# A change to a kernel

A Trainium2 kernel in raw Bass. Each change is traced through the code before it is run; then its result is given, and at the end why.

## The inputs

The reference program's inputs, by name, type and shape:

~~~text
L0_attn_x: float32 [2, 2048, 256]
L0_attn_norm_w: float32 [256]
L0_attn_in_proj_w: float32 [1024, 256]
L0_attn_conv_w: float32 [512, 4]
L0_attn_conv_b: float32 [512]
L0_attn_x_proj_w: float32 [48, 512]
L0_attn_dt_proj_w: float32 [512, 16]
L0_attn_dt_proj_b: float32 [512]
L0_attn_A_log: float32 [512, 16]
L0_attn_D: float32 [512]
L0_attn_out_proj_w: float32 [256, 512]
L0_ffn_w1_w: float32 [1024, 256]
L0_ffn_w1_s: float32 [1024]
L0_ffn_w2_w: float32 [1024, 256]
L0_ffn_w2_s: float32 [1024]
L0_ffn_h1_w: float32 [1024, 1024]
L0_ffn_h1_s: float32 [1024]
L0_ffn_h2_w: float32 [1024, 1024]
L0_ffn_h2_s: float32 [1024]
L0_ffn_w3_w: float32 [256, 1024]
L0_ffn_w3_s: float32 [256]
~~~

## The kernel

This version passes the check below. Parts that the changes do not touch are left out, as marked.

~~~python
from contextlib import ExitStack
import concourse.bass as bass
from concourse import mybir
ALU = mybir.AluOpType
ACT = mybir.ActivationFunctionType
AX = mybir.AxisListType
F32 = mybir.dt.float32
F32R = mybir.dt.float32r
I32 = mybir.dt.int32
P = 128
T = 256
TT = T // P
# ... lines 13 to 15 left out
class Steps:
    def __init__(self, sem, names):
        self.sem, self.names = sem, list(names)
        self.per_chunk = len(self.names)
    def at(self, chunk, name):
        return chunk * self.per_chunk + (2 * self.per_chunk + self.names.index(name) + 1)
    def piece(self, chunk, index):
        return chunk * (16 * self.per_chunk) + index * 16 + (2 * self.per_chunk + 1) * 16
def build(nc, x, in_proj, x_proj, dt_proj, out_proj, w1, w2, h1, h2, w3, cols, w3_s, out):
    B, L, DM = x.shape
    R, DI = dt_proj.shape
    N = (x_proj.shape[1] - R) // 2
    HID = w1.shape[1]
    CONV = 4
    DT, KM, HM = DI // P, DM // P, HID // P
# ... lines 31 to 33 left out
    at, col_at = 0, {}
# ... lines 35 to 42 left out
    with ctx:
        def sb(name, shape, dt=F32):
            return ctx.enter_context(nc.sbuf_tensor(name, shape, dt))
        def pb(name, shape):
            return ctx.enter_context(nc.psum_tensor(name, shape, F32))
        def sem(name):
            return ctx.enter_context(nc.semaphore(name))
        w_in = sb("w_in", [P, KM, 2 * DI])
        AT_DT, AT_C = 2 * 32, 3 * 32
# ... lines 52 to 63 left out
        ident = sb("ident", [P, P])
# ... lines 65 to 67 left out
        u_ext = sb("u_ext", [P, DT, CONV - 1 + T])
        with ExitStack() as until_last:
            uc, z, delta, X = ([until_last.enter_context(nc.sbuf_tensor(f"{k}0", [P, DT, T], F32))]
                               for k in ("uc", "z", "delta", "X"))
        last_set = [sb(f"last{i}", [P, DT, T], F32R) for i in range(4)]
        for k, tiles in zip(("uc", "z", "delta", "X"), (uc, z, delta, X)):
# ... lines 74 to 78 left out
        hT = e_sp[:, 2:4, :]
        dtx = xdbl[AT_DT:AT_DT + R, :]
        dtx_and_one = xdbl[AT_DT:AT_DT + R + 1, :]
        one_row = ident[0:XC, AT_DT + R:AT_DT + R + 1]
        all_stats = sb("stats", [P, 3, TT, 6])
# ... lines 84 to 91 left out
        S = [sb(f"S{i}", [P, DT, T]) for i in range(3)]
# ... lines 93 to 97 left out
        first_decay = sb("first_decay", [P, N, DT])
# ... lines 99 to 105 left out
        Rw = sb("Rw", [P, HM, T])
        Ghi = sb("Ghi", [P, HM, T], F32R)
        Glo = sb("Glo", [P, HM, T], F32R)
        xf_lo = sb("xf_lo", [P, KM, T], F32R)
# ... lines 110 to 115 left out
        STAGES = [(w, src, k) for w, src, n in ((w_1, w1, KM), (w_2, w2, KM), (w_h1, h1, HM), (w_h2, h2, HM))
                  for k in range(n)] + [(w_3, w3, k) for k in range(0, HM, SC // DM)]
# ... lines 118 to 121 left out
        END_PIECES = LAYER_PIECES + TT * HM
        dA = [pb(f"dA{i}", [P, 2, T]) for i in range(2)]
        sT = [pb(f"sT{i}", [P, DI]) for i in range(TT)]
        hP = [pb(f"hP{i}", [P, 2, T]) for i in range(2)]
        fP = [pb(f"fP{i}", [P, 2, T]) for i in range(2)]
        def c_(name, i, n=1):
            return col[:, col_at[name] + i:col_at[name] + i + n]
# ... lines 129 to 135 stand in the diff
        acc_vec = Steps(sem("acc_vec"), [f"y{t}_{n}" for n in range(N) for t in range(TT)])
# ... lines 137 to 155 stand in the diff
                        + [f"h1_{m}" for m in range(HM)])
        end_pe = Steps(sem("end_pe"), [f"h2_{m}" for m in range(HM)] + ["w3"])
        head_pool = Steps(sem("head_pool"), ["first_rate", "X"])
        ROOT = ["minus", "w", "h", "g", "s", "sw", "n", "r", "nmr"]
        head_ln = Steps(sem("head_ln"), ["minus", "w1", "v", "w", "h", "g", "s", "sw", "n", "r", "nmr", "mr"])
        tail_ln = Steps(sem("tail_ln"), [f"{s}_{k}" for s in "ox" for k in ROOT])
        end_ln = Steps(sem("end_ln"), ROOT)
# ... lines 163 to 165 left out
        end_pool = Steps(sem("end_pool"), ["lo1_0", "lo1_1", "lo2_0", "lo2_1", "out", "sum"])
# ... lines 167 to 195 left out
        last_ln = Steps(sem("last_ln"), [f"{s}_{k}" for s in "oxef" for k in ROOT])
# ... lines 197 to 203 left out
        first_pe = Steps(sem("first_pe"), ["hT", "u0", "u1", "z0", "z1", "xp", "d0", "d1", "cT"])
# ... lines 205 to 212 left out
        stage_marked = sem("stage_marked")
# ... lines 214 to 226 left out
        S_COUNT = len(STAGES)
        STAGE_BUF = [s % 7 if s < 20 else s - 20 for s in range(S_COUNT)]
# ... lines 229 to 238 left out
        def iterate(engine, body):
# ... lines 240 to 244 left out
            body(CHUNKS - 1, 1, (CHUNKS - 1) % 3, scan=True, tail=True, end=True)
# ... lines 246 to 254 left out
        USES = (["yT0", "yT1", "out"] + [f"h2_{m}" for m in range(2, HM)] + ["xfT", "w3"] + [f"a{i}" for i in range(HM // 2)]
                + [f"b{i}" for i in B_ORDER] + [f"h1_{m}" for m in range(HM)])
        def ring(par, use):
            return fP[(par + USES.index(use)) % 2]
        def last_reader(c, use, tail=True, end=True):
            def reader(c, name):
                if name[:2] == "yT":
                    return tail_vec, c - 1, f"yz{name[2]}"
                if name == "out":
                    return tail_vec, c - 1, "o_add"
                if name == "xfT":
                    return tail_vec, c - 1, "xf_lo"
# ... lines 267 to 273 stand in the diff
            assert len(USES) % 2 == 1
            at = USES.index(use) - 2
            while at >= 0:
                of_end = USES[at] == "w3" or USES[at].startswith("h2")
                if end if of_end else tail:
                    return reader(c, USES[at])
                at -= 2
            return reader(c - 1, USES[at + len(USES)])
        def bank_h2(gp, m):
            return hP[m] if m < 2 else ring(gp, f"h2_{m}")
# ... lines 284 to 311 left out
        def _(sp):
# ... lines 313 to 320 left out
            xp = x_proj.rearrange("(k p) n -> p k n", p=P)
            sp.wait_ge(gaps_clear, 1)
            sp.dma_start(w_x[:, :, AT_DT:AT_DT + R], xp[:, :, 0:R]).then_inc(small_in, 16)
            sp.dma_start(w_x[:, :, 0:N], xp[:, :, R:R + N]).then_inc(small_in, 16)
            sp.dma_start(w_x[:, :, AT_C:XC], xp[:, :, R + N:R + 2 * N]).then_inc(small_in, 16)
            sp.dma_start(w_dt[0:R, :], dt_proj).then_inc(small_in, 16)
            def load_stage(s):
                w, src, k = STAGES[s]
                if STAGE_USE[s]:
                    held = max(i for i in range(s) if STAGE_BUF[i] == STAGE_BUF[s])
                    sp.wait_ge(stage_marked, held + 1)
                rows = src.rearrange("(k p) n -> p k n", p=P)
                n = SC // src.shape[1]
                sp.dma_start(staging[STAGE_BUF[s]].rearrange("p (k n) -> p k n", k=n), rows[:, k:k + n, :])\
                  .then_inc(stage_in[STAGE_BUF[s]], 16)
# ... lines 336 to 435 left out
        def _(pool):
# ... lines 437 to 489 left out
                    pool.wait_ge(head_act.sem, head_act.at(c, "first_decay"))
# ... lines 491 to 495 left out
                    pool.wait_ge(head_act.sem, head_act.at(c, "first_decay"))
# ... lines 497 to 522 left out
            def head_step(h, hp, hs, first):
                if hs == 4:
                    pool.wait_ge(head_ln.sem, head_ln.at(h, "nmr"))
                    pool.wait_ge(tail_act.sem, tail_act.at(h - 2, "o_base"))
                    pool.tensor_tensor(mr[hp][:, :, :], hsm[:, 0:2, :],
                                       zeros[:, 0:2 * TT].rearrange("p (a t) -> p a t", t=TT),
                                       ALU.add).then_inc(head_ln.sem, 1)
                if hs == 28:
                    pool.wait_ge(head_vec.sem, head_vec.at(h, "delta"))
                    pool.wait_ge(carry_pool.sem, carry_pool.at(h - 1, "high"))
                    pool.wait_ge(A_made, 2)
                    pool.tensor_tensor(first_decay[:, :, :], A[:, :].rearrange("p (d n) -> p n d", n=N),
                                       delta[hp][:, None, :, 0].broadcast_to([P, N, DT]),
                                       ALU.mult).then_inc(head_pool.sem, 1)
                    pool.tensor_tensor(X[hp][:, :, :], delta[hp][:, :, :], uc[hp][:, :, :],
                                       ALU.mult).then_inc(head_pool.sem, 1)
                if hs == 29:
                    carry_in(h, 0, first)
# ... lines 541 to 563 left out
                    pool.wait_ge(end_act.sem, end_act.at(g, "w3"))
# ... lines 565 to 568 left out
                    pool.wait_ge(end_vec.sem, end_vec.at(g, "aggr"))
                    normal(end_ln, g, "", fmv, fsm, 0)
                if hs == 23:
                    pool.wait_ge(end_act.sem, end_act.at(g, "norm"))
# ... lines 573 to 600 left out
            for half in range(2):
                pool.tensor_tensor(carried[:, half * N // 2:(half + 1) * N // 2, :], none, none,
                                   ALU.add).then_inc(carry_pool.sem, 1)
            for s in ON_POOL:
                w, src, k = STAGES[s]
                n = SC // src.shape[1]
                pool.wait_ge(stage_in[STAGE_BUF[s]], 16 * (STAGE_USE[s] + 1))
                pool.tensor_tensor(w[:, k:k + n, :], staging[STAGE_BUF[s]].rearrange("p (k n) -> p k n", k=n),
                                   zeros[:, None, 0:1].broadcast_to([P, n, SC // n]), ALU.add).then_inc(stage_hi[1], 1)
# ... lines 610 to 618 left out
            pool.tensor_tensor(S[0][:, :, 0], S[0][:, :, 0], carried[:, 0, :], ALU.add).then_inc(scan_pool.sem, 1)
# ... lines 620 to 622 left out
            for name, rows, dst, free in (("low", slice(0, 4), last_set[0][:, :, :], (tail_vec, "yz1")),
# ... lines 624 to 627 left out
                pool.tensor_tensor(dst, Rw[:, rows, :], hi.bitcast(F32), ALU.subtract).then_inc(last_pool.sem, 1)
# ... lines 629 to 637 left out
        def _(pe):
# ... lines 639 to 641 left out
            def products(dst, lhs, rhs, k):
                for i in range(k):
                    mm = pe.matmul(dst, lhs(i), rhs(i), start=(i == 0), stop=(i == k - 1))
                return mm
            def split_products(dst, w, cols_, hi, lo, ks, used, landed, chunk, piece, second=None):
# ... lines 647 to 649 left out
                for j, i in enumerate(ks if piece is None else range(len(ks))):
# ... lines 651 to 655 left out
                    else:
                        if i % 2 == 0:
                            pe.wait_ge(landed.sem, landed.piece(chunk, piece + i // 2))
# ... lines 659 to 663 left out
                if piece is not None:
                    pe.wait_ge(used.sem, used.at(chunk, piece + len(ks) // 2 - 1))
                    mm = pe.nop()
                return mm
            def turn(c, third, n, t):
                if t == 0:
                    pe.wait_ge(scan_vec.sem, scan_vec.at(c, f"d23_{n}"))
                if n > 0:
                    pe.wait_ge(acc_vec.sem, acc_vec.at(c, f"y{t}_{n - 1}"))
                else:
                    pe.wait_ge(acc_vec.sem, acc_vec.at(c - 1, f"y{t}_{N - 1}"))
                for d in range(DT):
                    mm = pe.transpose(sT[t][:, d * P:(d + 1) * P], S[slot(third, n)][:, d, t * P:(t + 1) * P],
                                      ident[:, :])
                mm.then_inc(turn_pe.sem, 1)
            def count_stage(s):
                pe.wait_ge(stage_marked, s + 1)
                if s == 0:
                    pe.wait_ge(ones_rounded, 1)
                for i in range(2):
# ... lines 684 to 689 stand in the diff
                    pe.wait_ge(head_vec.sem, head_vec.at(h - 1, "delta"))
                    if h >= 3:
                        pe.wait_ge(end_act.sem, end_act.at(h - 3, "h2_1"))
                    for k in range(KM):
                        for t in range(TT):
# ... lines 695 to 713 stand in the diff
                    pe.wait_ge(head_act.sem, head_act.at(h, "dtx"))
                    if h == 1:
                        pe.wait_ge(dt_bias_in, 16)
                    for t in range(TT):
                        mm = pe.transpose(hP[1][:, 1, t * XC:(t + 1) * XC], xdbl[:, t * P:(t + 1) * P],
                                          ident[0:XC, 0:XC])
                    mm.then_inc(head_pe.sem, 1)
                    for q in range(2):
                        if q == 1:
                            pe.wait_ge(head_act.sem, head_act.at(h, "ct"))
                        for d in range(2):
                            m = 2 * q + d
                            mm = pe.matmul(hP[q][:, d, :], w_dt[:, m * P:(m + 1) * P], dtx_and_one,
                                           start=True, stop=True)
                        mm.then_inc(head_pe.sem, 1)
            def keep_warm(f, fp, count):
                steps, chunk, name = last_reader(f + 1, "h1_0")
                pe.wait_ge(steps.sem, steps.at(chunk, name))
                for _ in range(count):
                    pe.matmul(ring(1 - fp, "h1_0")[:, 0, 0:P], ident[:, :], ident[:, :], start=True, stop=True)
            def branch(f, fp, which, i, stream):
# ... lines 735 to 737 left out
                steps, chunk, reader = last_reader(f + 1, name)
                pe.wait_ge(steps.sem, steps.at(chunk, reader))
# ... lines 740 to 744 left out
                mm.then_inc(tail_pe.sem, 1)
            def hidden1_first(f, fp):
                pe.wait_ge(tail_pool.sem, tail_pool.at(f, "lo0_1"))
                steps, chunk, name = last_reader(f + 1, "h1_0")
                pe.wait_ge(steps.sem, steps.at(chunk, name))
# ... lines 750 to 753 left out
            def hidden1_second(f, fp):
# ... lines 755 to 759 left out
                mm.then_inc(tail_pe.sem, 1)
            def hidden1(f, fp, m, stream):
# ... lines 762 to 768 left out
                steps, chunk, name = last_reader(f + 1, f"h1_{m}")
                pe.wait_ge(steps.sem, steps.at(chunk, name))
                piece = 2 * HM + m * (HM // 2)
                split_products(ring(1 - fp, f"h1_{m}")[:, 0, :], w_h1, slice(m * P, (m + 1) * P), Ghi, Glo,
                               [(k + HM // 2) % HM for k in range(HM)],
                               tail_piece_used, tail_piece_in, f, piece if stream else None, second).then_inc(tail_pe.sem, 1)
            def hidden2(g, gp, m, stream, tail):
                second = None
                if m == 0:
                    pe.wait_ge(end_pool.sem, end_pool.at(g, "lo1_0"))
                    second = end_pool.sem, end_pool.at(g, "lo1_1")
                if m < 2:
                    pe.wait_ge(head_vec.sem, head_vec.at(g + 2, "delta"))
                else:
                    steps, chunk, name = last_reader(g + 2, f"h2_{m}", tail=tail)
                    pe.wait_ge(steps.sem, steps.at(chunk, name))
                split_products(bank_h2(gp, m)[:, 0, :], w_h2, slice(m * P, (m + 1) * P), Ghi, Glo, range(HM),
                               end_piece_used, end_piece_in, g, m * (HM // 2) if stream else None, second)\
                    .then_inc(end_pe.sem, 1)
            def hidden2_high(g):
                pe.wait_ge(head_vec.sem, head_vec.at(g + 2, "delta"))
# ... lines 790 to 794 left out
            def hidden2_low(g, m):
                pe.wait_ge(end_pool.sem, end_pool.at(g, "lo1_0"))
# ... lines 797 to 799 left out
                pe.wait_ge(end_pool.sem, end_pool.at(g, "lo1_1"))
# ... lines 801 to 805 left out
            def last_product(g, gp, stream, tail):
                steps, chunk, name = last_reader(g + 2, "w3", tail=tail)
# ... lines 808 to 810 left out
                if stream:
                    pe.wait_ge(end_pool.sem, end_pool.at(g, "lo2_1"))
# ... lines 813 to 820 left out
                    pe.nop().then_inc(end_pe.sem, 1)
                    return
                for t in range(TT):
                    for half in range(2):
                        pe.wait_ge(end_act.sem, end_act.at(g, f"hi2_{half}"))
                        for k in range(half * HM // 2, (half + 1) * HM // 2):
                            pe.matmul(bank[:, t, :], Ghi[:, k, toks[t]], w_3[:, k, :], start=(k == 0), stop=False)
                    for half in range(2):
                        pe.wait_ge(end_pool.sem, end_pool.at(g, f"lo2_{half}"))
# ... lines 830 to 832 left out
                mm.then_inc(end_pe.sem, 1)
            def tail_step(f, fp, hs):
                if hs == 2:
                    for i in range(2):
                        steps, chunk, name = last_reader(f + 1, f"yT{i}")
                        pe.wait_ge(steps.sem, steps.at(chunk, name))
                        for t in range(TT):
                            pe.wait_ge(acc_vec.sem, acc_vec.at(f, f"y{t}_{N - 1}"))
# ... lines 841 to 843 left out
                        mm.then_inc(tail_pe.sem, 1)
                if hs == 3:
                    pe.wait_ge(tail_vec.sem, tail_vec.at(f, "yz1"))
                    steps, chunk, name = last_reader(f + 1, "out")
                    pe.wait_ge(steps.sem, steps.at(chunk, name))
# ... lines 849 to 851 left out
                    mm.then_inc(tail_pe.sem, 1)
                if hs == 12:
                    pe.wait_ge(tail_act.sem, tail_act.at(f, "xf"))
                    steps, chunk, name = last_reader(f + 1, "xfT")
                    pe.wait_ge(steps.sem, steps.at(chunk, name))
# ... lines 857 to 860 left out
                    mm.then_inc(tail_pe.sem, 1)
# ... lines 862 to 883 left out
            def end_step(g, gp, hs, tail):
                if hs == 4:
                    with pe.If(some_lo[0] != 0):
                        for m in range(2):
                            hidden2(g, gp, m, True, tail)
                    with pe.Else():
                        for m in range(2):
                            hidden2_second(g, m)
                if 5 <= hs < 11:
                    with pe.If(some_lo[0] != 0):
# ... lines 894 to 899 stand in the diff
                    with pe.Else():
                        last_product(g, gp, False, tail)
            def body(c, par, third, scan=False, head=False, tail=False, end=False, prepare=False,
                     seq_start=None, head_seq_start=None):
                for hs in range(HALVES):
                    n = hs // 2
                    if scan and n > 0:
                        turn(c, third, n - 1, hs % 2)
                    if tail and n == 0:
                        turn(c - 1, (third + 2) % 3, N - 1, hs % 2)
                    if tail and hs == 3:
# ... lines 911 to 941 left out
            wait_first("hT")
# ... lines 943 to 955 left out
            wait_first("silu1")
            pe.wait_ge(small_in, 16 * SMALL)
            products(hP[1][0:XC, 0, :], lambda k: w_x[:, k, :], lambda k: uc[0][:, k, :], DT).then_inc(first_pe.sem, 1)
            wait_first("dtx")
# ... lines 960 to 969 left out
            pe.wait_ge(first_pe.sem, first_pe.at(0, "cT"))
            pe.sem_inc(head_pe.sem, head_pe.per_chunk)
# ... lines 972 to 1095 left out
        def _(act):
# ... lines 1097 to 1111 left out
            def staging_free(h, buf):
                if isinstance(h, int) and h == 1:
                    act.wait_ge(stage_marked, max(s for s in range(S_COUNT) if STAGE_BUF[s] == buf) + 1)
# ... lines 1115 to 1131 left out
                act.wait_ge(head_act.sem, head_act.at(h, "dtx"))
# ... lines 1133 to 1151 left out
            def halo(h, first):
                ahead, last = u_ext[:, :, 0:CONV - 1], u_ext[:, :, T:T + CONV - 1]
                def clear():
                    act.wait_ge(carry_clear, 2)
                    act.wait_ge(head_vec.sem, head_vec.at(h - 1, "tap2"))
                    act.copy(ahead, zeros[:, :, None].broadcast_to([P, DT, CONV - 1])).then_inc(head_act.sem, 1)
                def shift():
                    act.wait_ge(head_vec.sem, head_vec.at(h - 1, "tap2"))
                    act.copy(ahead, last).then_inc(head_act.sem, 1)
# ... lines 1161 to 1170 left out
            def head_step(h, hp, hs, first):
                if hs == 6:
                    act.wait_ge(head_ln.sem, head_ln.at(h, "nmr"))
                    normed(hn, xh, hsm, 2).then_inc(head_act.sem, 1)
                if hs == 9:
                    act.wait_ge(head_pe.sem, head_pe.at(h, "hT"))
                    for k in range(KM):
                        a = act.activation(hT[:, k, :], hP[0][:, k, :], ACT.Copy, scale=c_("norm_w", k))
                    a.then_inc(head_act.sem, 1)
                if hs == 10:
                    halo(h, first)
                if hs in (13, 14):
                    q = hs - 13
                    act.wait_ge(head_pe.sem, head_pe.at(h, f"u{q}"))
                    act.copy(u_ext[:, 2 * q:2 * q + 2, CONV - 1:], hP[(q + 1) % 2][:, :, :]).then_inc(head_act.sem, 1)
                if hs == 14:
                    act.wait_ge(head_act.sem, head_act.at(h, "u1"))
# ... lines 1188 to 1191 left out
                    a.then_inc(head_act.sem, 1)
                if hs == 21:
                    act.wait_ge(head_pe.sem, head_pe.at(h, "xp"))
                    act.wait_ge(head_pe.sem, head_pe.at(h - 1, "cT"))
                    act.wait_ge(b_stored.sem, b_stored.at(h - 1, "landed"))
                    act.activation(xdbl[:, :], hP[1][0:XC, 0, :], ACT.Identity, bias=one_row).then_inc(head_act.sem, 1)
                if hs == 22:
                    store_B(h, hp)
                if hs == 22:
                    act.wait_ge(head_pe.sem, head_pe.at(h, "cT"))
                    act.wait_ge(acc_vec.sem, acc_vec.at(h - 2, f"y{TT - 1}_{N - 1}"))
                    act.copy(CT[hp][:, :, :], hP[1][:, 1, 0:TT * XC].rearrange("p (t n) -> p t n", t=TT)[:, :, AT_C:XC])\
                       .then_inc(head_act.sem, 1)
                if hs in (23, 24):
# ... lines 1206 to 1208 left out
                    act.wait_ge(head_pe.sem, head_pe.at(h, f"d{q}"))
                    act.activation(delta[hp][:, 2 * q:2 * q + 2, :], hP[q][:, :, :], ACT.Relu)
                    act.activation(hP[q][:, :, :], hP[q][:, :, :], ACT.Abs).then_inc(head_act.sem, 1)
                if hs == 24:
                    act.wait_ge(head_act.sem, head_act.at(h, "v1"))
                    for q in range(2):
                        a = act.activation(hP[q][:, :, :], hP[q][:, :, :], ACT.Exp, scale=-1.0)
                    a.then_inc(head_act.sem, 1)
                if hs in (25, 29):
                    load_B(h, hp, (hs - 25) // 4)
                if hs == 28:
                    act.wait_ge(head_pool.sem, head_pool.at(h, "first_rate"))
                    act.activation(first_decay[:, :, :], first_decay[:, :, :], ACT.Exp).then_inc(head_act.sem, 1)
                if hs == 26:
                    act.wait_ge(head_vec.sem, head_vec.at(h, "res"))
                    for q in range(2):
                        a = act.activation(hP[q][:, :, :], hP[q][:, :, :], ACT.Ln, bias=1.0)
                    a.then_inc(head_act.sem, 1)
            def silus(h, hp, f, fp, head, tail):
                if tail:
                    act.wait_ge(tail_act.sem, tail_act.at(f, f"a{HM - 1}"))
                    for i in (1, 0):
                        half = slice(i * HM // 2, (i + 1) * HM // 2)
# ... lines 1232 to 1243 stand in the diff
                    act.wait_ge(xt_in.sem, xt_in.at(f, "landed"))
                    act.wait_ge(end_pool.sem, end_pool.at(f - 2, "sum"))
                    normed(o, xt, mr[fp], 0).then_inc(tail_act.sem, 1)
                if hs == 6:
                    act.wait_ge(tail_ln.sem, tail_ln.at(f, "o_nmr"))
                    normed(o, o, tsm, 0).then_inc(tail_act.sem, 1)
# ... lines 1250 to 1252 left out
                if hs == 14:
                    act.wait_ge(tail_pe.sem, tail_pe.at(f, "xfT"))
                    act.copy(xfT_hi, ring(1 - fp, "xfT")[:, :, :]).then_inc(tail_act.sem, 1)
                if hs in (16, 17):
                    if hs == 16:
                        act.wait_ge(end_pool.sem, end_pool.at(f - 1, "lo2_1"))
                    for i in (2 * hs - 32, 2 * hs - 31):
                        act.wait_ge(tail_pe.sem, tail_pe.at(f, f"a{i}"))
                        for t in range(2):
                            m = 2 * i + t
                            act.activation(Rw[:, m, :], ring(1 - fp, f"a{i}")[:, t, :], ACT.Copy,
                                           scale=c_("w1_s", m)).then_inc(tail_act.sem, 1)
                if hs in (19, 22):
                    half = 1 if hs == 19 else 0
                    rows = slice(half * HM // 2, (half + 1) * HM // 2)
                    if hs == 19:
                        act.wait_ge(end_pe.sem, end_pe.at(f - 1, "w3"))
                    act.wait_ge(tail_vec.sem, tail_vec.at(f, f"b{(half + 1) * HM // 2 - 1}"))
                    act.copy(Ghi[:, rows, :], Rw[:, rows, :]).then_inc(tail_act.sem, 1)
                if 25 <= hs < (31 if is_last(f) else 32):
# ... lines 1273 to 1275 left out
                    scaled(f, tail_act, tail_pe, f"h1_{m}", m, ring(1 - fp, f"h1_{m}"), c_("h1_s", m))
                if hs == 31 and not is_last(f):
                    m = HM - 1
                    gelu(f, tail_act, f"h1_{HM // 2 - 1}", 0)
                    scaled(f, tail_act, tail_pe, f"h1_{m}", m, ring(1 - fp, f"h1_{m}"), c_("h1_s", m))
                    round_half(f, tail_act, "gelu1_0", 0)
                    gelu(f, tail_act, f"h1_{m}", 1)
                    act.preload_act_table_set(LN_EXP)
            def scaled(c, steps, products, name, m, bank, scale):
                act.wait_ge(products.sem, products.at(c, name))
                act.activation(Rw[:, m, :], bank[:, 0, :], ACT.Copy, scale=scale).then_inc(steps.sem, 1)
            def gelu(c, steps, done, half):
                rows = slice(half * HM // 2, (half + 1) * HM // 2)
                act.wait_ge(steps.sem, steps.at(c, done))
                act.activation(Rw[:, rows, :], Rw[:, rows, :], ACT.Gelu).then_inc(steps.sem, 1)
            def round_half(c, steps, done, half):
                rows = slice(half * HM // 2, (half + 1) * HM // 2)
                act.wait_ge(steps.sem, steps.at(c, done))
                act.copy(Ghi[:, rows, :], Rw[:, rows, :]).then_inc(steps.sem, 1)
            def end_step(g, gp, hs):
                if hs == 0:
# ... lines 1297 to 1312 stand in the diff
                    act.copy(o[:, :, :], ring(gp, "w3")[:, :, :]).then_inc(end_act.sem, 1)
                if hs == 19:
                    act.wait_ge(end_ln.sem, end_ln.at(g, "nmr"))
                    normed(o, o, fsm, 0).then_inc(end_act.sem, 1)
            def body(c, par, third, scan=False, head=False, tail=False, end=False, prepare=False,
                     seq_start=None, head_seq_start=None):
                for hs in range(HALVES):
                    n = hs // 2
                    if head and hs == 24:
                        head_step(c + 1, 1 - par, hs, prepare if head_seq_start is None else head_seq_start)
                    if scan and hs % 2 == 0 and n > 0:
                        keep(c, third, n - 1)
                    if tail and hs == 0:
# ... lines 1326 to 1328 left out
                    if head and hs >= HALVES - 2:
                        front(c + 1, 1 - par, 0, hs % 2)
                    if tail and hs == 19:
# ... lines 1332 to 1354 left out
            act.copy(u_ext[:, :, 0:CONV - 1], zeros[:, :, None].broadcast_to([P, DT, CONV - 1])).then_inc(first_act.sem, 1)
            round_stage(0)
            wait_first(first_pe, "hT")
# ... lines 1358 to 1362 left out
            for q in range(2):
                wait_first(first_pe, f"u{q}")
                act.copy(u_ext[:, 2 * q:2 * q + 2, CONV - 1:], hP[1 - q][:, :, :]).then_inc(first_act.sem, 1)
# ... lines 1366 to 1372 left out
            for q in range(2):
                wait_first(first_vec, f"tap{q}_{CONV - 2}")
                act.activation(uc[0][:, 2 * q:2 * q + 2, :], hP[1 - q][:, :, :], ACT.Silu).then_inc(first_act.sem, 1)
                wait_first(first_pe, f"z{q}")
                act.activation(z[0][:, 2 * q:2 * q + 2, :], sT[q][:, :].rearrange("p (a b) -> p a b", a=2),
                               ACT.Silu).then_inc(first_act.sem, 1)
            act.preload_act_table_set(LN_EXP)
            wait_first(first_pe, "xp")
            act.copy(xdbl[:, :], hP[1][0:XC, 0, :]).then_inc(first_act.sem, 1)
            wait_first(first_act, "dtx")
# ... lines 1383 to 1425 left out
            act.wait_ge(end_pool.sem, end_pool.at(LAST - 2, "sum"))
            normed(o, xt, mr[1], 0).then_inc(last_act.sem, 1)
            act.wait_ge(scan_pool.sem, scan_pool.at(LAST - 1, f"dBu{N - 1}"))
            for name, a, b, dst in (("low", 0, 4, last_set[2][:, :, :]), ("mid", 4, 6, last_set[3][:, 0:2, :])):
                act.wait_ge(tail_act.sem, tail_act.at(LAST - 1, f"h1_{b - 1}"))
                act.activation(Rw[:, a:b, :], Rw[:, a:b, :], ACT.Gelu).then_inc(last_act.sem, 1)
                wait_last(last_act, f"e1_{name}")
                act.copy(dst, Rw[:, a:b, :]).then_inc(last_act.sem, 1)
            for m in (6, 7):
                gelu_tile((tail_pe.sem, tail_pe.at(LAST - 1, f"h1_{m}")), "e1", m, ring(1, f"h1_{m}")[:, 0, :],
# ... lines 1436 to 1450 left out
            for m in range(HM + 1):
                if m < HM:
                    wait_last(last_pe, f"a{m}")
                    act.activation(Rw[:, m, :], last_bank(f"a{m}")[:, 0, :], ACT.Silu,
                                   scale=c_("w1_s", m)).then_inc(last_act.sem, 1)
                if m > 0:
                    wait_last(last_vec, f"ab_p{m - 1}")
                    act.copy(last_hi(True, m - 1), Rw[:, m - 1, :]).then_inc(last_act.sem, 1)
            act.preload_act_table_set("gelu_and_others")
            for i, scale in ((1, "h1_s"), (2, "h2_s")):
                wait_last(last_vec, "ab_lo7" if i == 1 else "f1_lo7")
                for m in range(HM):
                    gelu_tile((last_pe.sem, last_pe.at(0, f"f{i}_{m}")), f"f{i}", m,
                              last_bank(f"f{i}_{m}")[:, 0, :], c_(scale, m), i == 2)
        @block.vector
        def _(dve):
# ... lines 1467 to 1470 left out
            def mark_stage(s):
# ... lines 1472 to 1477 left out
                dve.tensor_tensor(marks[s % 4].rearrange("p (k n) -> p k n", k=n),
                                  staging[STAGE_BUF[s]].rearrange("p (k n) -> p k n", k=n),
                                  w[:, k:k + n, :].bitcast(F32), ALU.not_equal).then_inc(stage_marked, 1)
            def stats(steps, c, names, src, stat, mv):
# ... lines 1482 to 1489 left out
            def back(c, third, n, half):
# ... lines 1491 to 1495 left out
                a = dve.tensor_tensor_scan(pair, dA[half][:, :, :].rearrange("p d t -> p (d t)"), pair, 0.0,
                                           ALU.mult, ALU.add)
                a.then_inc(scan_vec.sem, 1)
            def gather(c, par, n, t):
                dve.wait_ge(turn_pe.sem, turn_pe.at(c, f"t{t}_{n}"))
                y, w = acc[:, t, :], CT[par][:, t, n:n + 1]
                if n == 0:
                    dve.wait_ge(head_act.sem, head_act.at(c, "ct"))
                    dve.wait_ge(tail_pe.sem, tail_pe.at(c - 1, "yT1"))
                    a = dve.tensor_scalar(y, sT[t][:, :], w, None, ALU.mult)
                else:
                    dve.wait_ge(acc_vec.sem, acc_vec.at(c, f"y{t}_{n - 1}"))
# ... lines 1508 to 1532 stand in the diff
                    for q in range(2):
                        d = slice(2 * q, 2 * q + 2)
                        a = dve.scalar_tensor_tensor(X[hp][:, d, :], hP[q][:, :, :], 1.0, delta[hp][:, d, :],
                                                     ALU.add, ALU.subtract)
                    a.then_inc(head_vec.sem, 1)
                    dve.wait_ge(head_vec.sem, head_vec.at(h, "sum"))
                    for q in range(2):
                        d = slice(2 * q, 2 * q + 2)
                        a = dve.scalar_tensor_tensor(X[hp][:, d, :], X[hp][:, d, :], -1.0, hP[q][:, :, :],
                                                     ALU.add, ALU.subtract)
                    a.then_inc(head_vec.sem, 1)
                if hs == 27:
                    dve.wait_ge(head_act.sem, head_act.at(h, "l"))
                    for q in range(2):
                        d = slice(2 * q, 2 * q + 2)
                        a = dve.tensor_tensor(delta[hp][:, d, :], hP[q][:, :, :], X[hp][:, d, :], ALU.subtract)
                    a.then_inc(head_vec.sem, 1)
            def split_input(f, fp):
                dve.wait_ge(tail_act.sem, tail_act.at(f, "xf_hi"))
                dve.tensor_tensor(xfT_lo, ring(1 - fp, "xfT")[:, :, :], xfT_hi.bitcast(F32),
                                  ALU.subtract).then_inc(tail_vec.sem, 1)
            def tail_step(f, fp, hs, head):
                if hs == 1:
                    for i in range(2):
                        dve.wait_ge(tail_pe.sem, tail_pe.at(f, f"yT{i}"))
                        for d in (2 * i, 2 * i + 1):
                            y = ring(1 - fp, f"yT{i}")[:, d % 2, :]
                            a = dve.scalar_tensor_tensor(y, uc[fp][:, d, :], c_("D", d), y, ALU.mult, ALU.add)
                        a.then_inc(tail_vec.sem, 1)
                    for i in range(2):
                        dve.wait_ge(tail_vec.sem, tail_vec.at(f, f"y_d{i}"))
                        dve.tensor_tensor(z[fp][:, 2 * i:2 * i + 2, :], ring(1 - fp, f"yT{i}")[:, :, :],
                                          z[fp][:, 2 * i:2 * i + 2, :], ALU.mult).then_inc(tail_vec.sem, 1)
                if hs == 4:
                    dve.wait_ge(tail_act.sem, tail_act.at(f, "o_base"))
                    dve.wait_ge(tail_pe.sem, tail_pe.at(f, "out"))
                    dve.tensor_tensor(o[:, :, :], ring(1 - fp, "out")[:, :, :], o[:, :, :],
                                      ALU.add).then_inc(tail_vec.sem, 1)
                    dve.wait_ge(tail_vec.sem, tail_vec.at(f, "o_add"))
                    stats(tail_vec, f, ("o_stats", "o_aggr"), o, tstat, tmv)
                if hs == 8:
                    dve.wait_ge(tail_pool.sem, tail_pool.at(f, "x1"))
                    stats(tail_vec, f, ("x_stats", "x_aggr"), x1[fp], tstat, tmv)
                if hs in (19, 20, 21):
                    for i in {19: B_ORDER[:2], 20: B_ORDER[2:3], 21: B_ORDER[3:]}[hs]:
                        dve.wait_ge(tail_act.sem, tail_act.at(f, f"silu{2 * i // (HM // 2)}"))
                        dve.wait_ge(tail_pe.sem, tail_pe.at(f, f"b{i}"))
                        for t in range(2):
                            m = 2 * i + t
# ... lines 1582 to 1587 stand in the diff
            def body(c, par, third, scan=False, head=False, tail=False, end=False, prepare=False,
                     seq_start=None, head_seq_start=None):
                for hs in range(HALVES):
                    n = hs // 2
                    if scan:
                        back(c, third, n, hs % 2)
                    if hs % 2 == 0:
                        if scan and n >= 2:
                            gather(c, par, n - 2, 1)
                        if tail and n == 0:
                            gather(c - 1, 1 - par, N - 2, 1)
                    else:
                        if scan and n >= 1:
                            gather(c, par, n - 1, 0)
                        if tail and n == 0:
                            gather(c - 1, 1 - par, N - 1, 0)
                            gather(c - 1, 1 - par, N - 1, 1)
                    for h in rows_ahead(c, hs, 13):
                        dve.wait_ge(xh_in.sem, xh_in.at(h, "landed"))
# ... lines 1607 to 1617 stand in the diff
                    if isinstance(c, int) and c == 0 and hs == HALVES - 1:
                        dve.wait_ge(stage_counted, len(STAGES))
                        dve.tensor_reduce(inexact[:, 0:1], counts, AX.X, ALU.add).then_inc(flag_set, 1)
                        dve.wait_ge(flag_set, 1)
                        dve.tensor_scalar(some_inexact[:, :], inexact[:, 0:1], 0.0, None,
                                          ALU.is_gt).then_inc(flag_set, 1)
            def wait_first(steps, name):
                dve.wait_ge(steps.sem, steps.at(0, name))
            dve.wait_ge(xh_in.sem, xh_in.at(0, "landed"))
            stats(first_vec, 0, ("x_stats", "x_aggr"), xh, hstat, hmv)
            for s in range(3):
                mark_stage(s)
            for q in range(2):
                for k in range(CONV - 1):
                    if k == 0:
                        wait_first(first_act, f"base{q}")
                    else:
                        wait_first(first_vec, f"tap{q}_{k - 1}")
                    for i in range(2):
                        d = 2 * q + i
                        u = hP[1 - q][:, i, :]
                        a = dve.scalar_tensor_tensor(u, u_ext[:, d, k:k + T], c_("conv_w", d * CONV + k), u,
# ... lines 1640 to 1643 left out
            for q in range(2):
                pair = slice(2 * q, 2 * q + 2)
                wait_first(first_act, f"e{q}")
                dve.scalar_tensor_tensor(X[0][:, pair, :], hP[q][:, :, :], 1.0, delta[0][:, pair, :],
                                         ALU.add, ALU.subtract).then_inc(first_vec.sem, 1)
                wait_first(first_vec, f"sum{q}")
                dve.scalar_tensor_tensor(X[0][:, pair, :], X[0][:, pair, :], -1.0, hP[q][:, :, :],
                                         ALU.add, ALU.subtract).then_inc(first_vec.sem, 1)
            for q in range(2):
# ... lines 1653 to 1657 left out
                dve.tensor_tensor(X[0][:, pair, :], delta[0][:, pair, :], uc[0][:, pair, :],
                                  ALU.mult).then_inc(first_vec.sem, 1)
# ... lines 1660 to 1663 left out
            dve.sem_inc(head_vec.sem, head_vec.per_chunk)
# ... lines 1665 to 1685 left out
            for i in range(2):
                wait_last(last_vec, f"y_d{i}")
                dve.tensor_tensor(z[1][:, 2 * i:2 * i + 2, :], hP[i][:, :, :], z[1][:, 2 * i:2 * i + 2, :],
                                  ALU.mult).then_inc(last_vec.sem, 1)
# ... lines 1690 to 1774 left out
~~~

## The check

Each version is built for the chip and then run in the instruction-level simulator with its race detector on. The run must end, and the outputs must be finite and agree with the reference within bounds. A version can fail by a data race, a semaphore race, a deadlock, NaN or inf, wrong values, a read of memory that it has not written, or a refusal by the build. The simulator fills memory that was never written with NaN and refuses most reads of bytes that still belong to an earlier tile.

## Change 1, to the kernel above

~~~diff
--- before.py
+++ after.py
@@ -129,7 +129,7 @@
         B_ORDER = [(i + HM // 4) % (HM // 2) for i in range(HM // 2)]
         ahead_vec = Steps(sem("ahead_vec"), ["x_stats", "x_aggr"])
         head_vec = Steps(sem("head_vec"),
-                         ["z0", "z1", "tap0", "tap1", "tap2",
+                         ["tap0", "tap1", "tap2",
                           "sum", "res", "delta"])
         scan_vec = Steps(sem("scan_vec"),
                          [f"{k}{n}" for n in range(N) for k in ("d01_", "d23_")])
@@ -137,19 +137,19 @@
         tail_vec = Steps(sem("tail_vec"),
                          ["y_d0", "y_d1", "yz0", "yz1", "o_add", "o_stats", "o_aggr", "x_stats", "x_aggr", "xf_lo"] + [f"b{m}" for i in B_ORDER for m in (2 * i, 2 * i + 1)])
         end_vec = Steps(sem("end_vec"),
-                        ["stats", "aggr"])
+                        ["h2_6", "h2_7", "stats", "aggr"])
         head_act = Steps(sem("head_act"),
                          ["hn", "hT", "halo", "u0", "u1", "cbase", "silu0", "silu1",
-                          "zs", "dtx", "ct", "v0", "v1", "e", "l", "first_decay"])
+                          "zs0", "zs1", "dtx", "ct", "v0", "v1", "e", "l", "first_decay"])
         decay_act = Steps(sem("decay_act"), [f"{k}{n}" for n in range(N) for k in ("e01_", "e23_")])
         carry_act = Steps(sem("carry_act"), [f"h{n}" for n in range(N)])
         tail_act = Steps(sem("tail_act"),
                          ["o_base", "o_norm", "xf", "xf_hi"] + [f"a{m}" for m in range(HM)]
                          + ["silu1", "silu0", "hi0_1", "hi0_0"] + [f"h1_{m}" for m in range(HM - 1)]
                          + ["gelu1_0", f"h1_{HM - 1}", "hi1_0", "gelu1_1", "hi1_1"])
-        end_act = Steps(sem("end_act"), [f"h2_{m}" for m in range(HM - 1)]
-                        + ["gelu2_0", f"h2_{HM - 1}", "hi2_0", "gelu2_1", "hi2_1", "w3", "norm"])
-        head_pe = Steps(sem("head_pe"), ["hT", "z0", "z1", "u0", "u1", "xp", "cT", "d0", "d1"])
+        end_act = Steps(sem("end_act"), [f"h2_{m}" for m in range(HM - 2)]
+                        + ["gelu2_0", "hi2_0", "gelu2_1", "hi2_1", "w3", "norm"])
+        head_pe = Steps(sem("head_pe"), ["hT", "u0", "u1", "z0", "z1", "xp", "cT", "d0", "d1"])
         turn_pe = Steps(sem("turn_pe"), [f"t{t}_{n}" for n in range(N) for t in range(TT)])
         tail_pe = Steps(sem("tail_pe"),
                         ["yT0", "yT1", "out", "xfT"] + [f"a{i}" for i in range(HM // 2)] + [f"b{i}" for i in B_ORDER]
@@ -267,7 +267,7 @@
                 if name == "w3":
                     return end_act, c - 2, "w3"
                 if name.startswith("h2"):
-                    return end_act, c - 2, name
+                    return end_vec if name in ("h2_6", "h2_7") else end_act, c - 2, name
                 if name.startswith("h1"):
                     return tail_act, c - 1, name
                 return (tail_act if name[0] == "a" else tail_vec), c - 1, f"{name[0]}{2 * int(name[1:]) + 1}"
@@ -684,6 +684,12 @@
                     mm = pe.matmul(counts, ones_r[:, :], marks[s % 4][:, i * 2 * T:(i + 1) * 2 * T],
                                    start=(s == 0 and i == 0), stop=(s == S_COUNT - 1 and i == 1))
                 mm.then_inc(stage_counted, 1)
+            def in_products(first, q):
+                for d in range(2):
+                    m = first + 2 * q + d
+                    mm = products(hP[1 - q][:, d, :], lambda k: w_in[:, k, m * P:(m + 1) * P],
+                                  lambda k: hT[:, k, :], KM)
+                mm.then_inc(head_pe.sem, 1)
             def head_step(h, hp, hs):
                 if hs == 8:
                     pe.wait_ge(head_act.sem, head_act.at(h, "hn"))
@@ -695,19 +701,16 @@
                             mm = pe.transpose(hP[0][:, k, t * P:(t + 1) * P], hn[:, t, k * P:(k + 1) * P],
                                               ident[:, :])
                     mm.then_inc(head_pe.sem, 1)
-                if 11 <= hs < 15:
-                    q = hs - 11
-                    if q == 0:
+                if hs in (12, 13):
+                    if hs == 12:
                         pe.wait_ge(head_act.sem, head_act.at(h, "hT"))
-                    elif q >= 2:
-                        pe.wait_ge(head_vec.sem, head_vec.at(h, ("z0", "z1")[q - 2]))
-                    for d in range(2):
-                        m = (2 * q + d + DT) % (2 * DT)
-                        mm = products(hP[(q + 1) % 2][:, d, :], lambda k: w_in[:, k, m * P:(m + 1) * P],
-                                      lambda k: hT[:, k, :], KM)
-                    mm.then_inc(head_pe.sem, 1)
+                    in_products(0, hs - 12)
+                if hs == 19:
+                    pe.wait_ge(head_vec.sem, head_vec.at(h, "tap2"))
+                    for q in range(2):
+                        in_products(DT, q)
                 if hs == 20:
-                    pe.wait_ge(head_act.sem, head_act.at(h, "silu1"))
+                    pe.wait_ge(head_act.sem, head_act.at(h, "zs1"))
                     products(hP[1][0:XC, 0, :], lambda k: w_x[:, k, :], lambda k: uc[hp][:, k, :],
                              DT).then_inc(head_pe.sem, 1)
                 if hs == 22:
@@ -894,6 +897,11 @@
                         hidden2(g, gp, hs - 3, True, tail)
                     with pe.Else():
                         hidden2(g, gp, hs - 3, False, tail)
+                if hs == 14:
+                    steps, chunk, name = last_reader(g + 2, "w3", tail=tail)
+                    pe.wait_ge(steps.sem, steps.at(chunk, name))
+                    for _ in range(10):
+                        pe.matmul(ring(gp, "w3")[:, 0, 0:P], ident[:, :], ident[:, :], start=True, stop=True)
                 if hs == 15:
                     with pe.If(some_lo[0] != 0):
                         last_product(g, gp, True, tail)
@@ -1232,12 +1240,15 @@
                         act.activation(Rw[:, half, :], Rw[:, half, :], ACT.Silu).then_inc(tail_act.sem, 1)
                 if head:
                     act.wait_ge(head_vec.sem, head_vec.at(h, "tap2"))
-                    staging_free(h, 3)
                     for q in range(2):
-                        act.activation(uc[hp][:, 2 * q:2 * q + 2, :], hP[(q + 1) % 2][:, :, :],
+                        uc_half = uc[hp][:, 2 * q:2 * q + 2, :]
+                        act.activation(uc_half, uc_half, ACT.Silu).then_inc(head_act.sem, 1)
+                    staging_free(h, 6)
+                    act.wait_ge(tail_pe.sem, tail_pe.at(h - 2, "out"))
+                    for q in range(2):
+                        act.wait_ge(head_pe.sem, head_pe.at(h, f"z{q}"))
+                        act.activation(z[hp][:, 2 * q:2 * q + 2, :], hP[1 - q][:, :, :],
                                        ACT.Silu).then_inc(head_act.sem, 1)
-                    act.wait_ge(head_vec.sem, head_vec.at(h, "z1"))
-                    act.activation(z[hp][:, :, :], z[hp][:, :, :], ACT.Silu).then_inc(head_act.sem, 1)
                 act.preload_act_table_set(LN_EXP)
             def tail_step(f, fp, hs):
                 if hs == 2:
@@ -1297,16 +1308,16 @@
                     round_half(g, tail_act, "gelu1_1", 1)
                 if hs == 12:
                     round_half(g, end_act, "gelu2_1", 1)
-                if 4 <= hs < 12:
+                if 4 <= hs < 10:
                     m = hs - 4
                     if m == 0:
                         act.wait_ge(end_pool.sem, end_pool.at(g, "lo1_1"))
-                    if m == HM - 1:
-                        gelu(g, end_act, f"h2_{HM // 2 - 1}", 0)
                     scaled(g, end_act, end_pe, f"h2_{m}", m, bank_h2(gp, m), c_("h2_s", m))
                 if hs == 11:
+                    gelu(g, end_act, f"h2_{HM // 2 - 1}", 0)
                     round_half(g, end_act, "gelu2_0", 0)
-                    gelu(g, end_act, f"h2_{HM - 1}", 1)
+                    act.wait_ge(end_vec.sem, end_vec.at(g, "h2_7"))
+                    gelu(g, end_act, f"h2_{HM - 3}", 1)
                     act.preload_act_table_set(LN_EXP)
                 if hs == 16:
                     act.wait_ge(end_pe.sem, end_pe.at(g, "w3"))
@@ -1508,25 +1519,18 @@
                     a = dve.scalar_tensor_tensor(y, sT[t][:, :], w, y, ALU.mult, ALU.add)
                 a.then_inc(acc_vec.sem, 1)
             def head_step(h, hp, hs):
-                if hs in (12, 13):
-                    q = hs - 12
-                    if q == 0:
-                        if h == 1:
-                            dve.wait_ge(stage_marked, max(s for s in range(S_COUNT) if STAGE_BUF[s] == 6) + 1)
-                        dve.wait_ge(tail_pe.sem, tail_pe.at(h - 2, "out"))
-                    dve.wait_ge(head_pe.sem, head_pe.at(h, f"z{q}"))
-                    dve.tensor_scalar(z[hp][:, 2 * q:2 * q + 2, :], hP[(q + 1) % 2][:, :, :], 1.0, None,
-                                      ALU.mult).then_inc(head_vec.sem, 1)
                 if hs in (16, 17, 18):
                     k = hs - 16
                     if k == 0:
                         dve.wait_ge(head_act.sem, head_act.at(h, "cbase"))
                     else:
                         dve.wait_ge(head_vec.sem, head_vec.at(h, f"tap{k - 1}"))
+                    if k == CONV - 2 and h == 1:
+                        dve.wait_ge(stage_marked, max(s for s in range(S_COUNT) if STAGE_BUF[s] == 3) + 1)
                     for d in range(DT):
                         u = hP[(d // 2 + 1) % 2][:, d % 2, :]
-                        a = dve.scalar_tensor_tensor(u, u_ext[:, d, k:k + T], c_("conv_w", d * CONV + k), u,
-                                                     ALU.mult, ALU.add)
+                        a = dve.scalar_tensor_tensor(uc[hp][:, d, :] if k == CONV - 2 else u, u_ext[:, d, k:k + T],
+                                                     c_("conv_w", d * CONV + k), u, ALU.mult, ALU.add)
                     a.then_inc(head_vec.sem, 1)
                 if hs == 25:
                     dve.wait_ge(head_act.sem, head_act.at(h, "e"))
@@ -1582,6 +1586,13 @@
                             dve.scalar_tensor_tensor(Rw[:, m, :], ring(1 - fp, f"b{i}")[:, t, :], c_("w2_s", m),
                                                      Rw[:, m, :], ALU.mult, ALU.mult).then_inc(tail_vec.sem, 1)
             def end_step(g, gp, hs):
+                if hs in (11, 12):
+                    m = hs - 5
+                    if m == 6:
+                        dve.wait_ge(end_pool.sem, end_pool.at(g, "lo1_1"))
+                    dve.wait_ge(end_pe.sem, end_pe.at(g, f"h2_{m}"))
+                    dve.tensor_scalar(Rw[:, m, :], ring(gp, f"h2_{m}")[:, 0, :], c_("h2_s", m), None,
+                                      ALU.mult).then_inc(end_vec.sem, 1)
                 if hs == 18:
                     dve.wait_ge(end_pool.sem, end_pool.at(g, "out"))
                     stats(end_vec, g, ("stats", "aggr"), o, fstat, fmv)
@@ -1607,11 +1618,13 @@
                         stats(ahead_vec, h, ("x_stats", "x_aggr"), xh, hstat, hmv)
                     if tail and hs == 15:
                         split_input(c - 1, 1 - par)
+                    if head and hs == 18:
+                        head_step(c + 1, 1 - par, hs)
                     if end:
                         end_step(c - 2, par, hs)
                     if tail:
                         tail_step(c - 1, 1 - par, hs, head)
-                    if head:
+                    if head and hs != 18:
                         head_step(c + 1, 1 - par, hs)
                     for s in stages_at(c, hs, MARK_AT):
                         mark_stage(s)
~~~

### Trace

1. The hunks in order.
- `head_vec` drops "z0", "z1": per_chunk 8 → 6.
- `end_vec` gains "h2_6", "h2_7" (4 names). `head_act` "zs" becomes "zs0", "zs1". `end_act` drops h2_6 and h2_7. `head_pe` order becomes hT, u0, u1, z0, z1.
- `last_reader`: h2_6 and h2_7 map to `end_vec`.
- PE: `in_products` writes `hP[1 - q]`; u at hs 12, 13; z at hs 19; xp waits "zs1".
- PE `end_step` hs 14: ten matmuls into `ring(gp, "w3")`.
- ACT `silus`: Silu in place on `uc`; Silu from `hP` into `z`.
- ACT `end_step`: `scaled` only for m 0..5; both gelus at hs 11.
- DVE `head_step`: z copies removed; the last tap writes `uc[hp]`.
- DVE `end_step` hs 11, 12: `Rw[:, 6]`, `Rw[:, 7]` from the ring banks.
- DVE `body`: `head_step` at hs 18 moves ahead of end and tail.

2. Sizes. `d = 2 * q + i` over q, i in 0..1 gives DT = 4; `for m in (6, 7)` and `m = hs - 4` below 12 give HM = 8.

3. Counts per chunk against names.
- `head_vec`: three taps, sum, res, delta = 6, in order.
- `head_pe`: hT (8), u0 (12), u1 (13), z0, z1 (19), xp (20), cT, d0, d1 (22) = 9, in order.
- `head_act` in `silus`: four increments, silu0, silu1, zs0, zs1, formerly three. Matches.
- `end_act`: h2_0..5, gelu2_0 and hi2_0 and gelu2_1 (hs 11), hi2_1 (hs 12), w3, norm = 12 names, 12 increments.
- `end_vec`: h2_6, h2_7, stats, aggr.
The seeding of these semaphores and the `sem_inc` calls for skipped chunks are mostly left out; the printed ones use `per_chunk` and follow the new lists.

4. Ring banks. USES indices: yT0 0, yT1 1, out 2, h2_2..h2_7 3..8, xfT 9, w3 10. With par 0, h2_6 uses fP[1] and h2_7 fP[0]. `last_reader(.., "h2_6")` gives `end_act` h2_4, "h2_7" gives h2_5; both names survive. "xfT" gives USES[7] = `end_vec` h2_6 and "w3" gives USES[8] = `end_vec` h2_7. The conditional parses as one tuple with the steps chosen first. With end false, xfT falls back to yT1, unaffected.

5. DVE reads of h2_6 and h2_7. Each waits `end_pe` h2_m. The other engine on fP[1] before it is ACT reading h2_4, which PE awaited before writing h2_6, so the chain holds. Write of `Rw[:, 6]` against earlier readers: the Pool read is covered by `end_pool` "lo1_1", and PE h2_0 waited lo1_0. ACT's latest earlier accesses to those rows are the gelu1_1 and hi1_1 steps; the Pool waits behind lo1_1 are left out, and the ACT version leaned on the same wait at m == 0. ACT's gelu on rows 4..7 waits `end_vec` h2_7 and `end_act` h2_5; h2_4 and h2_6 have lower counts. Closed.

6. Cycle check, hs 11 and 12. ACT hs 11 waits DVE hs 12. DVE hs 12 `back` needs decays from ACT at some earlier point; the `front` placement in ACT's body is left out except for `hs >= HALVES - 2`. If ACT issues `front` for DVE's hs 12 slice after its hs 11 `end_step`, a cycle would follow; the lines are not printed, so this stays open. DVE `gather` at hs 12 (n = 6, state 4, t 1) needs the PE turn of state 4 at hs 11, issued before any hs 12 wait. `gather` at hs 11 needs the turn at hs 10. PE hs 12 tail waits DVE h2_6 (hs 11), and `turn(c, .., 5, 0)` at hs 12 waits acc y0_4 from DVE hs 11. No printed cycle. PE h2_7 is at hs 10.

7. Warm matmuls at PE hs 14. They wait `end_vec` h2_7 (DVE hs 12), then write `ring(gp, "w3")[:, 0, 0:P]` with `start=True`. The next use of that bank is w3 itself at hs 15, which starts with `start=(k == 0)` and overwrites. USES[11] a0 takes the other bank; a1 (index 12) waits `end_act` w3. When a1 is issued by PE is left out, and is unchanged. The Trainium skill, "TensorE: Matmul & The Clock Gate", states matmuls start and end in program order, so the PE-to-PE writes are ordered. The streamed branch of `last_product` is partly left out.

8. u products at hs 12, 13. u0 writes hP[1], u1 writes hP[0]. The hs 12 wait on `head_act` hT covers ACT's read of hP[0]. hP[1] was last read by ACT `scaled` h2_1 of chunk g = h − 3, at hs 5, and PE hs 8 waits `end_act.at(h - 3, "h2_1")`. Weight columns: m = 0..3 for u, 4..7 for z; the old code gave q = 2, 3 → m 0..3 into hP[1], hP[0]. Same mapping, and ACT reads `hP[(q + 1) % 2]`.

9. Taps. "cbase" (body left out) writes hP after "u1". Taps 0 and 1 update hP in place; tap 2 reads hP and writes `uc[hp]`: one PSUM input, one SBUF input, a pointer scalar, legal. Earlier readers of `uc[hp]`, chunk h − 2: DVE `y_d` at hs 1 of this body, whose completion DVE itself awaits (`tail_vec` y_d{i}); Pool's X product, PE's xp and ACT's in-place Silu two chunks back, ordered through the scan and delta waits. For h == 1 the `stage_marked` wait on buffer 3 moves from ACT to DVE; those marks are DVE's own, at `MARK_AT` positions that are left out. The old DVE wait for buffer 6 sat at hs 12 and covered stage 13 at the latest stage index below 20 (6, 13, 26 if present); buffer 3 holds 3, 10, 17, 23. If the last of these is marked after hs 18 of chunk 0, DVE waits on itself. ACT formerly waited for it at `silus`, around hs 19, ahead of PE hs 20 and later DVE steps, which suggests but does not prove an earlier mark.

10. z products at hs 19. PE waits `head_vec` tap2, closing DVE's reads of both hP banks. ACT's silu on `uc` no longer touches PSUM. ACT z reads wait z0, z1; z0 in hP[1], z1 in hP[0], distinct banks, so reading hP[1] during the z1 write is no collision. `z[hp]` of chunk h − 2 was read by PE "out", awaited by ACT; "out" itself waited yz1. xp writes hP[1] after zs1, which also covers silu0, silu1 for `uc`. d0 into hP[0] follows the "dtx" wait, later than zs1.

11. Cycle check at hs 19. ACT `silus` waits PE z at hs 19. PE before that: turn at hs 19 and tail b products. b in DVE waits ACT silu, issued first in `silus`. PE's b products wait on `tail_act` a-steps or `tail_vec` b-steps; a b at PE hs ≤ 19 that waits on DVE hs 19 needs `tail_act` silu1, which precedes the z wait. DVE hs 19 and 20 `back` may need ACT `front`, placement unseen. The hT buffer (`e_sp[:, 2:4]`) is now read until hs 19; the next writer of `e_sp` is left out, apart from ACT's hT at hs 9, ordered by `head_pe` hT of the next chunk.

12. Weighing. No printed line gives a certain fault. Open risks rest on omitted code: a deadlock at steps 6 or 9, another user of `e_sp` rows 2:4 between hs 14 and 19. The riskiest printed access is the z write into hP, closed by the "tap2" wait. A pass is forecast.

Verdict before the run: it passes the check (chance of passing: 62 in 100).

### Result

The version failed with a data race.

~~~text
RaceCondition: Single-core race (core 0)
WRITE(Ghi) without proper synchronization with prior op READ(Ghi) which is PE instruction #801, but this WRITE is only synchronized with PE instructions through #780.
Prior Instruction I-7447 :  PE Matmult wait:S[end_act]>=30 out=[dt.float32@fP0_set:[[512, 128], [1, 256]]] in=[dt.float32r@Ghi_set:[[2048, 128], [1, 256]], dt.float32r@w_h2_set+896:[[8192, 128], [1, 128]]] start_tensor_calc=True stop_tensor_calc=False tile_size=(128, 128) tile_position=(0, 0) 
Current Instruction I-27367 : ACT TensorCopy wait:S[end_act]>=31 out=[dt.float32r@Ghi_set:[[2048, 128], [1, 1024]]] in=[dt.float32@Rw_set:[[2048, 128], [1, 1024]]]  update:S[end_act]++1
~~~

## Trying a fix

The current instruction is ACT's copy of `Rw` rows 0..3 into `Ghi[:, 0:4, :]` (1024 elements from offset 0), waiting for `end_act` 31, which is "gelu2_0" (24 + 7). The prior one is PE #801. Its `w_h2` offset 896 = 7 * 128 makes it the h2_7 product reading `Ghi`, which itself waits for `end_act` 30, "h2_5". ACT is ordered only through PE #780. Formerly `scaled` for m = 7 waited `end_pe` "h2_7" before `round_half(g, end_act, "gelu2_0", 0)`. The change gave that evacuation to DVE and placed ACT's wait for `end_vec` "h2_7" after the copy. A repair must put that wait before the copy. DVE signals it only after waiting `end_pe` "h2_7", so moving the existing line suffices. The half-1 copy at hs 12 already follows it.

~~~diff
--- before.py
+++ after.py
@@ -1316,6 +1316,6 @@
                 if hs == 11:
                     gelu(g, end_act, f"h2_{HM // 2 - 1}", 0)
+                    act.wait_ge(end_vec.sem, end_vec.at(g, "h2_7"))
                     round_half(g, end_act, "gelu2_0", 0)
-                    act.wait_ge(end_vec.sem, end_vec.at(g, "h2_7"))
                     gelu(g, end_act, f"h2_{HM - 3}", 1)
                     act.preload_act_table_set(LN_EXP)
~~~

With the wait first, the copy follows DVE's h2_7 read, hence every h2 product that reads `Ghi` or `Glo`. Increments and their order stay the same, so no count moves. ACT already waited there at hs 11, and DVE's h2_7 needs neither hi2_0 nor lo2_0 in printed lines, so no new cycle is visible. What remains is a second fault hidden by this one, such as another user of `e_sp` rows 2:4. A pass is likely. Chance of passing: 85 in 100.

The patched version passed the check.

The run confirms that the race on `Ghi` is gone and that nothing else the check sees was hidden behind it; the patched version was not run on a chip. The patch cures the fault and keeps the whole change. It gives up the overlap of ACT's low-half copy with DVE's scaling of h2_7. A wait for `end_pe` "h2_7" at the same place would order the copy after the products alone, so the sentence "A repair must put that wait before the copy" is too strict: either wait there orders the copy.

## Why change 1 failed

The rule comes from the Trainium skill, "Trainium Architecture — The Big Picture": engines run in parallel and synchronize only through semaphores. Before the change, the order was a by-product of the wait inside ACT's `scaled`. "TensorE: Matmul & The Clock Gate" states that matmuls end in program order, so the patch's wait for "h2_7" covers the h2_6 products too. A chip is exposed as well: a late h2_6 or h2_7 product would read the new `Ghi` values and give wrong sums (not run).

The trace in hindsight. Step 5 visited this hunk but followed only `Rw` and the ring banks: "ACT's gelu on rows 4..7 waits `end_vec` h2_7 and `end_act` h2_5 ... Closed." No step visited the `Ghi` write in `round_half`; step 3 only counted it as "hi2_0". The trace never listed the `end_pe` waits that left ACT together with `scaled` for m = 6, 7. All the lines needed were printed, `hidden2` passing `Ghi, Glo, range(HM)` among them.

Step 12's "No printed line gives a certain fault" is false, and so is its claim that the z write into hP is the riskiest printed access. Step 9's "buffer 3 holds 3, 10, 17, 23" is false as well, though it has no part in this failure. `hP[0][:, k, ...]` allows `KM` at most 2, and the two slices of `marks` give `SC` = 1024, so there are at most 2 + 2 + 8 + 8 + 2 = 22 stages, numbered to 21. The last stage in buffer 3 is 17. The open risks of steps 6, 9 and 11 stand unchanged in the patched version and did not show in its simulator run.

To carry over. When a PSUM evacuation moves from one engine to another, list the semaphore waits the first engine loses, and check each of its later accesses that those waits ordered, here the copy into `Ghi`, against the instructions on other engines that conflict with it, here the matmuls that still read that buffer. A replacement wait on the first engine counts only if it stands before the access.
